# A change to a kernel

A Trainium2 kernel in raw Bass. Each change is traced through the code before it is run; then its result is given, and at the end why.

## The inputs

From the reference program:

~~~python
kernel_name = 'mk_xattn_ffn_d1_seqx_r8_9e84fe'
~~~

The reference program's inputs, by name, type and shape:

~~~text
x: float32 [4, 256, 256]
ctx_1024: float32 [4, 256, 128]
L0_xattn_Wq: float32 [256, 2048]
L0_xattn_Wk: float32 [128, 2048]
L0_xattn_Wv: float32 [128, 2048]
L0_xattn_Wo: float32 [2048, 256]
L0_xattn_gq: float32 [128]
L0_xattn_gk: float32 [128]
L0_ffn_W_fc: float32 [1024, 256]
L0_ffn_W_proj: float32 [256, 1024]
~~~

## The kernel

This version passes the check below. Parts that the changes do not touch are left out, as marked.

~~~python
import math
import concourse.bass as bass
from concourse import mybir
from contextlib import ExitStack
def xattn_ffn(nc, x, ctx, Wq, Wk, Wv, Wo, gq, gk, W_fc, W_proj, out):
    f32 = mybir.dt.float32
    f32r = mybir.dt.float32r
    bf16 = mybir.dt.bfloat16
    ALU = mybir.AluOpType
    ACT = mybir.ActivationFunctionType
    AX = mybir.AxisListType
    P = 128
    B, SQ, DIM = x.shape
    SKV, CD = ctx.shape[1:]
    D = gq.shape[0]
    H = Wq.shape[1] // D
    HID = W_fc.shape[0]
    GROUP = 64
    NT = B * SQ // P
    KC = DIM // P
    HT = HID // P
    HALF = B * SQ // 2
    QT = SQ // P
    KT = SKV // P
    T4 = HALF // P
    PAIRS = H // 2
    STEPS = B * PAIRS
    UT = 2 * KT
    NG = 2 * KC * HID // GROUP
    CHUNKS = 16
    CG = NG // CHUNKS
# ... lines 32 to 36 left out
    out_v = out.rearrange("b (t p) d -> p (b t) d", p=P)
    flat3 = "p a b -> p (a b)"
    es = ExitStack()
    with es:
        def sb(name, shape, dt=f32):
            return es.enter_context(nc.sbuf_tensor(name, shape, dt))
        def sem(name):
            return es.enter_context(nc.semaphore(name))
        xt = sb("xt", [P, NT, DIM])
        ct = sb("ct", [P, NT, CD])
        Wqr = [sb(f"Wqr{i}", [P, KC, 2 * D]) for i in range(2)]
        Wkr = [sb(f"Wkr{i}", [P, 2 * D]) for i in range(2)]
        Wvr = sb("Wvr", [P, H, D])
        Wor = sb("Wor", [P, H, DIM])
# ... lines 51 to 56 left out
        mhalf = sb("mhalf", [P, NT])
        stats = sb("stats", [P, NT, 6])
        mv = sb("mv", [P, NT, 2])
        lnv = sb("lnv", [P, NT])
        rstd = sb("rstd", [P, NT])
        xn = sb("xn", [P, NT, DIM])
        xTh = sb("xTh", [P, B, KC, SQ], f32r)
        xTl = sb("xTl", [P, B, KC, SQ], f32r)
        cTh = sb("cTh", [P, NT, P], f32r)
        cTl = sb("cTl", [P, NT, P], f32r)
        ch = sb("ch", [P, NT, CD], f32r)
        cl = sb("cl", [P, NT, CD], f32r)
        WvT = sb("WvT", [P, H, CD])
        WWh = sb("WWh", [P, H, DIM], f32r)
        WWl = sb("WWl", [P, H, DIM], f32r)
        wb = Wvr[:, :, :].rearrange(flat3).bitcast(bf16).rearrange("p (n k) -> p n k", k=GROUP)
# ... lines 73 to 76 left out
        wt = Wor[:, 0:H // 2, :].rearrange(flat3).bitcast(bf16).rearrange("p (n k) -> p n k", k=GROUP)
        w1b = wt[:, 0:NG // 2, :].rearrange(flat3).rearrange("p (j d) -> p j d", j=HT)
        w2b = wt[:, NG // 2:NG, :].rearrange(flat3).rearrange("p (c h) -> p c h", c=KC)
        w1T = sb("w1T", [P, KC, HID], f32r)
        w2T = sb("w2T", [P, HT, DIM], f32r)
        Wqk = sb("Wqk", [P, 2 * PAIRS * KC * D], f32r)
        Wkh = sb("Wkh", [P, PAIRS, 2 * D], f32r)
        Wkl = sb("Wkl", [P, PAIRS, 2 * D], f32r)
# ... lines 85 to 98 stand in the diff
        Pr = [sb(f"Pr{u}", [P, QT, SKV]) for u in range(2)]
        PTh = [sb(f"PTh{u}", [P, KT, SQ], f32r) for u in range(2)]
        PTl = [sb(f"PTl{u}", [P, KT, SQ], f32r) for u in range(2)]
        Oh = [sb(f"Oh{u}", [P, SQ], f32r) for u in range(2)]
        Ol = [sb(f"Ol{u}", [P, SQ], f32r) for u in range(2)]
        def kept(place, n):
            part = place[:, n * KC * 2 * D:(n + 1) * KC * 2 * D]
            return part.rearrange("p (c n) -> p c n", c=KC)
        homes = [(w1T[:, :, :].rearrange(flat3), 0), (w1T[:, :, :].rearrange(flat3), 2),
                 (w2T[:, :, :].rearrange(flat3), 0), (w2T[:, :, :].rearrange(flat3), 2)]
# ... lines 109 to 111 left out
        fpr = [place.rearrange(flat3).rearrange("p (n k) -> p n k", k=GROUP) for place in (WvT[:, :, :], Wor[:, H // 2:H, :])]
        hr = [qn[:, :, :].rearrange(flat3), kn[:, :, :].rearrange(flat3)]
        h4 = [Wor[:, H // 2 + 2 * n:H // 2 + 2 * n + 2, :].rearrange(flat3) for n in range(3)]
        ha = ct[:, :, :].rearrange(flat3).rearrange("p (g t) -> p g t", g=2)
# ... lines 116 to 121 stand in the diff
            return es.enter_context(nc.psum_tensor(name, [P, 512], f32))
        bA = bank("bA")
        bB = bank("bB")
        bS = [bank("bS0"), bank("bS1")]
        bT = [bank("bT0"), bank("bT1")]
        bO = bank("bO")
        bY = bank("bY")
# ... lines 129 to 136 left out
        s_out = sem("s_out")
# ... lines 138 to 171 left out
        q_done = sem("q_done")
        k_done = sem("k_done")
        sqq_done = sem("sqq_done")
        sqk_done = sem("sqk_done")
        sse_done = sem("sse_done")
        r_done = sem("r_done")
        qn_done = sem("qn_done")
        kn_done = sem("kn_done")
        qt_done = sem("qt_done")
        kt_done = sem("kt_done")
        qh_done = sem("qh_done")
        ql_done = sem("ql_done")
# ... lines 184 to 190 stand in the diff
        pn_done = [sem("pn_done0"), sem("pn_done1")]
        pt_done = [sem("pt_done0"), sem("pt_done1")]
        pth_done = [sem("pth_done0"), sem("pth_done1")]
# ... lines 194 to 204 left out
        rk_done = sem("rk_done")
        f1_done = sem("f1_done")
        hr_act = sem("hr_act")
        hr_dve = sem("hr_dve")
        hs_done = sem("hs_done")
        sh_done = sem("sh_done")
# ... lines 211 to 217 stand in the diff
        yo_done = sem("yo_done")
        WARM = [15, 6]
        wv_banks = [bO, bY, bS[0], bS[1]]
# ... lines 221 to 227 stand in the diff
            return m + sum(m > after for after in FS_AFTER)
        def h_bank(m):
            return turns[h_turn(m) % 4]
        def fs_turn(g):
            return h_turn(FS_AFTER[g]) + 1
        def fs_bank(g):
            return turns[fs_turn(g) % 4]
        RELU_DVE = [m for m in range(2 * HT) if m % 3 == 2 and m > HT - 2]
        relus_act = [sum(k not in RELU_DVE for k in range(m + 1)) for m in range(2 * HT)]
        relus_dve = [sum(k in RELU_DVE for k in range(m + 1)) for m in range(2 * HT)]
        X_CALLS = [(0, bT[0]), (1, bB), (2, bY), (3, bY), (0, bY), (1, bA), (2, bO), (3, bO)]
# ... lines 239 to 241 left out
        C_TILES = [slice(0, KT), slice(KT, KT + 4), slice(KT + 4, NT)]
        def pair(n):
            return 0 <= n < STEPS
# ... lines 245 to 247 left out
        def _(sp):
            def load_k(n):
                if n >= 2:
                    sp.wait_ge(wkl_done, n - 1)
                p = 2 * D * n
                sp.dma_start(Wkr[n % 2][:, :], Wk[:, p:p + 2 * D]).then_inc(s_wk[n % 2], 16)
            def load_q(n):
                if n == 3:
                    sp.wait_ge(wql1_done, 1)
                elif n >= 2:
                    sp.wait_ge(wql_done, max(n - 2, 1))
                p = 2 * D * n
                sp.dma_start(Wqr[n % 2][:, :, :],
                             Wq.rearrange("(c p) n -> p c n", p=P)[:, :, p:p + 2 * D]).then_inc(s_wq[n % 2], 16)
            def load_wv(m):
                hs_ = slice(m * H // 2, (m + 1) * H // 2)
                sp.dma_start(Wvr[:, hs_, :], Wv.rearrange("p (h d) -> p h d", d=D)[:, hs_, :]).then_inc(s_wv[m], 16)
            def load_wo(m):
                hs_ = slice(m * H // 2, (m + 1) * H // 2)
                sp.dma_start(Wor[:, hs_, :], Wo.rearrange("(h p) n -> p h n", p=P)[:, hs_, :]).then_inc(s_wo[m], 16)
            sp.dma_start(xt[:, 0:QT, :], x_v[:, 0:QT, :]).then_inc(s_x[0], 16)
            load_k(0)
            sp.dma_start(ct[:, 0:KT, :], ctx_v[:, 0:KT, :]).then_inc(s_c[0], 16)
            load_q(0)
            sp.dma_start(ct[:, KT:NT, :], ctx_v[:, KT:NT, :]).then_inc(s_c[1], 16)
# ... lines 273 to 280 left out
            sp.dma_start(xt[:, QT:NT, :], x_v[:, QT:NT, :]).then_inc(s_x[1], 16)
            load_k(3)
            load_q(3)
            for n in range(4, PAIRS):
                load_k(n)
                load_q(n)
                if n == 5:
                    sp.wait_ge(ww_done, PAIRS)
                    sp.dma_start(fpr[0].rearrange(flat3).rearrange("p (j d) -> p j d", j=HT),
# ... lines 290 to 299 stand in the diff
            gp.memset(identb[:, :], 0.0).then_inc(s_mem, 1)
            gp.memset(mhalf[:, :], -0.5).then_inc(s_mem, 1)
            gp.memset(ones[:, :], 1.0).then_inc(s_const, 1)
# ... lines 303 to 306 left out
            def ln_rstd(call, b, rows=1):
                s = slice(b * QT, (b + rows) * QT)
                gp.wait_ge(s_lnv, call)
                gp.tensor_tensor(rstd[:, s], lnv[:, s], mhalf[:, 0:QT * rows], ALU.pow).then_inc(s_rstd, 1)
            def ln_norm(b, call, k):
                gp.wait_ge(s_rstd, call)
                t = b * QT + k
                last = gp.tensor_scalar(xn[:, t, :], xt[:, t, :], mv[:, t, 0:1], rstd[:, t:t + 1],
                                        ALU.subtract, ALU.mult)
                if k == QT - 1:
                    last.then_inc(s_xn, 1)
            def split_k_hi(n):
                gp.wait_ge(s_wk[n % 2], 16 * (n // 2 + 1))
                gp.tensor_scalar(Wkh[:, n, :], Wkr[n % 2][:, :], 1.0, 1.0, ALU.mult, ALU.mult).then_inc(wkh_done, 1)
# ... lines 321 to 324 left out
            def split_q_hi(n):
                gp.wait_ge(s_wq[n % 2], 16 * (n // 2 + 1))
                gp.tensor_scalar(Wqh[n], Wqr[n % 2][:, :, :], 1.0, 1.0, ALU.mult, ALU.mult).then_inc(wqh_done, 1)
# ... lines 328 to 332 left out
                gp.tensor_tensor(Wql[n], Wqr[n % 2][:, :, :], Wqh[n].bitcast(f32), ALU.subtract).then_inc(wql_done, 1)
            def norms(n):
                gp.wait_ge(sqk_done, n + 1)
# ... lines 336 to 345 stand in the diff
                    last = gp.tensor_scalar(Pr[u][:, t, :], Pr[u][:, t, :], rs[u][:, t:t + 1], 1.0,
                                            ALU.mult, ALU.mult)
                last.then_inc(pn_done[u], 1)
            def ctx_low(b):
                gp.wait_ge(ch_done, b + 1)
                s = slice(KT * b, KT * (b + 1))
                gp.tensor_tensor(cl[:, s, :], ct[:, s, :], ch[:, s, :].bitcast(f32), ALU.subtract).then_inc(cl_done, 1)
            def ternary(c):
# ... lines 354 to 359 left out
                gp.tensor_tensor(wt[:, CG * c:CG * (c + 1), :], wpos[p][:, :, :],
                                 gsr[p][:, :].unsqueeze(2).broadcast_to([P, CG, GROUP]), ALU.mult).then_inc(t_done, 1)
            def key_norms(n):
# ... lines 363 to 374 stand in the diff
            split_k_lo(0)
            split_q_lo(0)
            key_norms(0)
# ... lines 378 to 385 left out
            for i in range(-1, STEPS):
                if pair(i + 2) and i >= 0:
# ... lines 388 to 395 left out
                if pair(i + 1):
# ... lines 397 to 404 left out
                if pair(i + 1):
# ... lines 406 to 410 left out
            def rsqrt_f(g):
                gp.wait_ge(fv_done, g + 1)
                gp.tensor_tensor(fr[:, g * T4:(g + 1) * T4], fv[:, g * T4:(g + 1) * T4], mhalf[:, 0:T4],
                                 ALU.pow).then_inc(fr_done, 1)
            for m in range(2 * HT - 2):
                g, j = divmod(m, HT)
                gp.wait_ge(h4_done, m + 1)
                if j == 0:
                    gp.tensor_scalar(ha[:, g, :], h4[m % 3], 1.0, 1.0, ALU.mult, ALU.mult).then_inc(ha_done, 1)
                else:
                    gp.wait_ge(ha_done, m)
                    gp.tensor_tensor(ha[:, g, :], ha[:, g, :], h4[m % 3], ALU.add).then_inc(ha_done, 1)
                if m == 2:
                    ln_rstd(2 * B, B - 1)
# ... lines 425 to 430 stand in the diff
            act.dma_start(gkt[:, :], gk.rearrange("(p o) -> p o", o=1)).then_inc(s_g, 16)
            def ctx_hi(n, src):
                act.wait_ge(ct_turned, n + 1)
                s = C_TILES[n]
                act.activation(cTh[:, s, :].rearrange(flat3), src, ACT.Copy).then_inc(cth_done, 1)
            def ctx_copy(b):
                s = slice(KT * b, KT * (b + 1))
                act.activation(ch[:, s, :], ct[:, s, :], ACT.Copy).then_inc(ch_done, 1)
            def x_hi(call):
                b, src = X_CALLS[call - 1]
                act.wait_ge(x_turned, call)
                act.activation(xTh[:, b, :, :].rearrange(flat3), src[:, :], ACT.Copy).then_inc(xh_done, 1)
            def square_k(n):
# ... lines 444 to 447 left out
                    act.wait_ge(sse_done, n)
                for j in range(UT):
                    last = act.activation(sqj[:, UT + j, :], bB[:, j * D:(j + 1) * D], ACT.Square,
# ... lines 451 to 461 stand in the diff
                act.wait_ge(qt_done, n + 1)
                if n >= 1:
                    act.wait_ge(s_done[1], n)
                act.activation(qh[:, :, :].rearrange(flat3), bT[0][:, :], ACT.Copy).then_inc(qh_done, 1)
            def k_hi(n):
                act.wait_ge(kt_done, n + 1)
                act.activation(kh[:, :, :].rearrange(flat3), bT[1][:, :], ACT.Copy, scale=gg[:, 0:1]).then_inc(kh_done, 1)
            def exps(n, u):
                act.wait_ge(nb_done[u], n + 1)
                if n >= 1:
# ... lines 472 to 479 stand in the diff
                if n >= 1:
                    act.wait_ge(av_done[u], n)
                act.activation(PTh[u][:, :, :].rearrange(flat3), bT[u][:, :], ACT.Copy).then_inc(pth_done[u], 1)
            def o_hi(n, u):
# ... lines 484 to 486 left out
                act.activation(Oh[u][:, :], bO[:, u * SQ:(u + 1) * SQ], ACT.Copy).then_inc(oh_done[u], 1)
            def ternary(c):
                half, k = divmod(c, CHUNKS // 2)
                act.wait_ge(s_ffn[half], 16)
                act.activation(wb[:, CG * c:CG * (c + 1), :].rearrange(flat3),
                               fpr[half][:, CG * k:CG * (k + 1), :].rearrange(flat3), ACT.Copy, scale=2.0).then_inc(t_wb, 1)
            def wv_copy(n):
                act.wait_ge(wv_turned, n + 1)
                act.activation(WvT[:, 4 * n:4 * n + 4, :].rearrange(flat3), wv_banks[n][:, :], ACT.Copy).then_inc(wvt_done, 1)
            def ww_hi(n):
                act.wait_ge(ww_done, n + 1)
                act.activation(WWh[:, 2 * n:2 * n + 2, :].rearrange(flat3), ww_banks[n][:, :],
                               ACT.Copy).then_inc(wwh_done, 1)
            def weights(n):
                act.wait_ge(w_turned, n + 1)
                act.activation((w1T[:, n, :] if n < 2 else w2T[:, 4 * (n - 2):4 * (n - 2) + 4, :].rearrange(flat3)),
                               wt_banks[n][:, :].bitcast(bf16), ACT.Copy).then_inc(wT_act, 1)
            def relu(m):
# ... lines 505 to 507 left out
                act.activation(hr[m % 2], h_bank(m)[:, :], ACT.Relu).then_inc(hr_act, 1)
            def hidden(m):
                g, j = divmod(m, HT)
# ... lines 511 to 517 stand in the diff
                if m >= 3:
                    act.wait_ge(ha_done, m - 2)
                act.activation(h4[m % 3], bank_[:, :], ACT.Square).then_inc(h4_done, 1)
            act.wait_ge(s_const, 3)
            act.activation(sqj[:, 0, 0:1], ones[:, :], ACT.Exp).then_inc(s_table, 1)
            ctx_hi(0, bS[0][:, 0:KT * P])
            act.wait_ge(s_wq[0], 16)
            act.activation(Wqh[0], Wqr[0][:, :, :], ACT.Copy).then_inc(wqh0_done, 1)
            x_hi(1)
            act.wait_ge(s_table, 1)
            square_k(0)
            ctx_copy(0)
# ... lines 530 to 540 stand in the diff
                    k_hi(i + 1)
                if pair(i + 2):
                    square_k(i + 2)
                if pair(i - 1):
# ... lines 545 to 550 left out
                if pair(i):
# ... lines 552 to 556 left out
                if pair(i):
                    p_hi(i, 1)
                if pair(i + 1):
# ... lines 560 to 562 left out
                if pair(i):
# ... lines 564 to 570 left out
                if pair(i + 2):
                    q_hi(i + 2)
                if i in X_AT:
                    x_hi(X_AT[i])
                if pair(i + 1):
# ... lines 576 to 578 left out
                if pair(i + 3):
# ... lines 580 to 588 left out
            for m in range(1, 2 * HT):
                hidden(m)
                if m == 1:
                    x_hi(7)
                if m + 2 < 2 * HT and m + 2 not in RELU_DVE:
# ... lines 594 to 599 stand in the diff
                pe.matmul(dst, sth, mvh, start=start, stop=False, **kw)
                pe.matmul(dst, sth, mvl, start=False, stop=False, **kw)
                return pe.matmul(dst, stl, mvh, start=False, stop=stop, **kw)
            def turn_ctx(n, dst):
                s = C_TILES[n]
                for t in range(s.start, s.stop):
                    last = pe.transpose(dst[:, (t - s.start) * P:(t - s.start + 1) * P], ct[:, t, :], ident[:, :])
                last.then_inc(ct_turned, 1)
            def turn_x(call):
                b, dst = X_CALLS[call - 1]
                pe.wait_ge(s_xn, call)
                for c in range(KC):
                    for t in range(QT):
                        last = pe.transpose(dst[:, (QT * c + t) * P:(QT * c + t + 1) * P],
                                            xn[:, QT * b + t, c * P:(c + 1) * P], ident[:, :])
                last.then_inc(x_turned, 1)
            def keys(n):
# ... lines 617 to 620 left out
                if n - 3 in X_AT and X_CALLS[X_AT[n - 3] - 1][1] is bB:
                    pe.wait_ge(xl_done, X_AT[n - 3])
                if n >= 1:
                    pe.wait_ge(kn_done, n)
                for t in range(KT):
                    last = three(bB[:, t * 2 * D:(t + 1) * 2 * D], cTh[:, KT * b + t, :], cTl[:, KT * b + t, :],
                                 Wkh[:, n % PAIRS, :], Wkl[:, n % PAIRS, :], True, True)
                last.then_inc(k_done, 1)
            def queries(n):
                b = n // PAIRS
                if n == 1:
                    pe.wait_ge(wql1_done, 1)
                else:
                    pe.wait_ge(wql_done, min(max(n, 1), PAIRS - 1))
                if n % PAIRS == 0:
                    pe.wait_ge(xl_done, b + 1)
                if n >= 1:
                    pe.wait_ge(qn_done, n)
                for t in range(QT):
                    s = slice(t * P, (t + 1) * P)
                    for c in range(KC):
                        last = three(bA[:, t * 2 * D:(t + 1) * 2 * D], xTh[:, b, c, s], xTl[:, b, c, s],
                                     Wqh[n % PAIRS][:, c, :], Wql[n % PAIRS][:, c, :], c == 0, c == KC - 1)
                last.then_inc(q_done, 1)
            def turn_q(n):
                pe.wait_ge(qn_done, n + 1)
                if n == 0:
                    pe.wait_ge(xl_done, 1)
                if n >= 2:
                    pe.wait_ge(ptl_done[0], n - 1)
                for t in range(QT):
                    for u in range(2):
                        last = pe.transpose(bT[0][:, u * SQ + t * P:u * SQ + (t + 1) * P], qn[:, 2 * t + u, :], ident[:, :])
                last.then_inc(qt_done, 1)
            def turn_k(n):
                pe.wait_ge(kn_done, n + 1)
# ... lines 657 to 664 left out
            def scores(n, u):
# ... lines 666 to 668 left out
                if n == 0:
                    pe.wait_ge(wvt_done, H // 4)
                if n >= 1:
                    pe.wait_ge(exp_done[u], n)
                for t in range(QT):
                    s = slice(t * P, (t + 1) * P)
                    last = three(bS[u][:, t * SKV:(t + 1) * SKV], qh[:, u, s], ql[:, u, s], kh[:, u, :], kl[:, u, :],
                                 True, True)
                last.then_inc(s_done[u], 1)
            def turn_p(n, u):
# ... lines 679 to 681 left out
                for t in range(QT):
# ... lines 683 to 686 left out
            def attend(n, u):
                b, p = divmod(n, PAIRS)
# ... lines 689 to 697 left out
                for k in range(KT):
                    last = three(bO[:, u * SQ:(u + 1) * SQ], ch[:, KT * b + k, :], cl[:, KT * b + k, :],
                                 PTh[u][:, k, :], PTl[u][:, k, :], k == 0, k == KT - 1)
                last.then_inc(av_done[u], 1)
            def project(n, u):
                b, p = divmod(n, PAIRS)
# ... lines 704 to 710 left out
                for t in range(QT):
                    s = slice(t * P, (t + 1) * P)
                    last = three(bY[:, t * DIM:(t + 1) * DIM], Oh[u][:, s], Ol[u][:, s],
                                 WWh[:, 2 * p + u, :], WWl[:, 2 * p + u, :],
                                 first and t == 0, False, skip_group_check=True)
# ... lines 716 to 722 left out
            def wv_wo(n):
# ... lines 724 to 730 left out
                for t in range(2):
                    last = pe.matmul(ww_banks[n][:, t * DIM:(t + 1) * DIM], WvT[:, 2 * n + t, :],
                                     Wor[:, 2 * n + t, :], start=True, stop=True)
                last.then_inc(ww_done, 1)
            def turn_w(n):
                if n == 0:
                    pe.wait_ge(t_done, CHUNKS)
                    pe.wait_ge(kn_done, STEPS)
# ... lines 739 to 744 left out
                dst = wt_banks[n][:, :].bitcast(bf16)
                for t in range(8):
                    if n < 2:
                        src = w1b[:, t, n * P:(n + 1) * P]
                    else:
                        j, c = 4 * (n - 2) + t // 2, t % 2
                        src = w2b[:, c, j * P:(j + 1) * P]
                    last = pe.transpose(dst[:, t * P:(t + 1) * P], src, identb[:, :])
                last.then_inc(w_turned, 1)
            def h_free(turn):
                m = turn - 4 - sum(turn - 4 >= fs_turn(g) for g in range(2))
                if turn - 4 == fs_turn(0):
                    pe.wait_ge(fv_done, 1)
                else:
                    pe.wait_ge(sl_done, m + 1)
            def up(m):
                g, j = divmod(m, HT)
# ... lines 762 to 772 left out
                if m >= 4:
                    h_free(h_turn(m))
                dst = h_bank(m)[:, :].rearrange("p (r t) -> p r t", r=2)
                for c in range(KC):
                    w = w1T[:, c, j * P:(j + 1) * P]
                    pe.matmul(dst, w, xTh[:, 2 * g:2 * g + 2, c, :], start=c == 0, stop=False)
                    last = pe.matmul(dst, w, xTl[:, 2 * g:2 * g + 2, c, :], start=False, stop=c == KC - 1)
                last.then_inc(f1_done, 1)
            pe.wait_ge(s_const, 3)
            for n in range(sum(WARM)):
                if n == WARM[0]:
                    pe.wait_ge(s_c[0], 16)
                    turn_ctx(0, bS[0][:, 0:KT * P])
                pe.transpose(bA[:, 0:P], ident[:, :], ident[:, :])
# ... lines 787 to 789 left out
            turn_ctx(1, bS[1])
            turn_ctx(2, bS[0][:, KT * P:2 * KT * P])
            queries(0)
# ... lines 793 to 804 stand in the diff
                    attend(i - 1, 1)
                if i == STEPS - 2:
                    turn_w(1)
                if pair(i):
                    turn_p(i, 0)
                if pair(i - 1):
# ... lines 811 to 813 left out
                if pair(i + 1):
# ... lines 815 to 817 left out
                if pair(i):
                    turn_p(i, 1)
                if pair(i - 1):
                    project(i - 1, 1)
                if pair(i + 1):
# ... lines 823 to 831 left out
                if pair(i):
# ... lines 833 to 837 left out
                if pair(i + 2):
                    turn_q(i + 2)
                if i == 4:
                    pe.wait_ge(kn_done, i + 3)
                    turn_x(X_AT[i])
                if i == STEPS - 3:
                    pe.wait_ge(qn_done, STEPS)
# ... lines 845 to 848 left out
                if pair(i + 3):
                    queries(i + 3)
# ... lines 851 to 853 left out
                if pair(i + 2):
                    turn_k(i + 2)
                if i == -1:
                    wv_wo(3)
# ... lines 858 to 863 stand in the diff
                if m == 0:
                    pe.wait_ge(wT_dve, 2)
                    for u in range(2):
# ... lines 867 to 880 stand in the diff
                    last = pe.matmul(fs_bank(g)[:, col:col + 1], part[:, t * P:(t + 1) * P], ones[:, :],
                                     start=first and t == 0, stop=False, skip_group_check=True)
                if final:
                    last.then_inc(fs_done, 1)
            attend(STEPS - 1, 1)
            up(2)
            project(STEPS - 1, 0)
            up(3)
# ... lines 889 to 895 stand in the diff
                if m == 3:
                    pe.wait_ge(xl_done, 7)
                    turn_x(8)
                if m == FS_AFTER[0] - 3:
                    h_free(fs_turn(0))
                    pe.wait_ge(ha_done, HT)
# ... lines 902 to 915 stand in the diff
                for t in range(b * QT, (b + rows) * QT):
                    last = dve.bn_stats(stats[:, t, :], xt[:, t, :])
                last.then_inc(s_st, 1)
            def ln_second(b, call, rows=1):
                dve.wait_ge(s_st, call)
                for t in range(b * QT, (b + rows) * QT):
# ... lines 922 to 924 left out
                s = slice(b * QT, (b + rows) * QT)
                dve.tensor_scalar(lnv[:, s], mv[:, s, 1], EPS, None, ALU.add).then_inc(s_lnv, 1)
            def ln_norm(b, call):
                dve.wait_ge(s_rstd, call)
                for t in range(b * QT, (b + 1) * QT):
                    last = dve.tensor_scalar(xn[:, t, :], xt[:, t, :], mv[:, t, 0:1], rstd[:, t:t + 1],
                                             ALU.subtract, ALU.mult)
                last.then_inc(s_xn, 1)
            def low(dst, src, hi):
                return dve.tensor_tensor(dst, src, hi.bitcast(f32), ALU.subtract)
            def ctx_lo(n, src):
                dve.wait_ge(cth_done, n + 1)
                s = C_TILES[n]
                low(cTl[:, s, :].rearrange(flat3), src, cTh[:, s, :].rearrange(flat3)).then_inc(ctl_done, 1)
            def x_lo(call):
# ... lines 940 to 960 stand in the diff
            def k_lo(n):
                dve.wait_ge(kh_done, n + 1)
                dve.scalar_tensor_tensor(kl[:, :, :].rearrange(flat3), bT[1][:, :], gg[:, 0:1],
                                         kh[:, :, :].rearrange(flat3).bitcast(f32),
# ... lines 965 to 977 stand in the diff
                    dve.wait_ge(pn_done[u], n)
                dve.reciprocal(rs[u][:, :], su[u][:, :]).then_inc(rec_done[u], 1)
            def p_lo(n, u):
                dve.wait_ge(pth_done[u], n + 1)
                low(PTl[u][:, :, :].rearrange(flat3), bT[u][:, :], PTh[u][:, :, :].rearrange(flat3)).then_inc(ptl_done[u], 1)
            def o_lo(n, u):
                dve.wait_ge(oh_done[u], n + 1)
                low(Ol[u][:, :], bO[:, u * SQ:(u + 1) * SQ], Oh[u][:, :]).then_inc(ol_done[u], 1)
            def t_scale(c):
                w2x = wb[:, CG * c:CG * (c + 1), :]
                dve.wait_ge(t_wb, c + 1)
                dve.tensor_reduce(gsum[:, :], w2x, AX.X, ALU.add, apply_absolute_value=True).then_inc(t_sum, 1)
# ... lines 990 to 992 left out
                dve.tensor_scalar(gsr[c % 2][:, :], gsum[:, :], 0.5 / GROUP, CLIP, ALU.mult, ALU.max).then_inc(t_scr, 1)
            def t_compare(c):
                w2x = wb[:, CG * c:CG * (c + 1), :]
                scale = gsr[c % 2][:, :].unsqueeze(2).broadcast_to([P, CG, GROUP])
                dve.wait_ge(t_scr, c + 1)
                dve.tensor_tensor(wpos[c % 2][:, :, :], w2x, scale, ALU.is_gt)
                dve.scalar_tensor_tensor(wneg[c % 2][:, :, :], w2x, -1.0, scale, ALU.mult, ALU.is_gt).then_inc(t_pn, 1)
            def residual(b):
                dve.wait_ge(y_done, 2 * PAIRS * (b + 1))
                dst = xt[:, QT * b:QT * (b + 1), :].rearrange(flat3)
                dve.tensor_tensor(dst, bY[:, :], dst, ALU.add).then_inc(x1_done, 1)
            def ww_lo(n):
                dve.wait_ge(wwh_done, n + 1)
                s = slice(2 * n, 2 * n + 2)
                low(WWl[:, s, :].rearrange(flat3), ww_banks[n][:, :], WWh[:, s, :].rearrange(flat3)).then_inc(wwl_done, 1)
            def weights(n):
                dve.wait_ge(w_turned, n + 1)
                dve.tensor_copy((w1T[:, n, :] if n < 2 else w2T[:, 4 * (n - 2):4 * (n - 2) + 4, :].rearrange(flat3)),
                                wt_banks[n][:, :].bitcast(bf16)).then_inc(wT_dve, 1)
            def relu(m):
                dve.wait_ge(f1_done, m + 1)
                dve.wait_ge(hs_done, m - 1)
                dve.tensor_scalar(hr[m % 2], h_bank(m)[:, :], 0.0, None, ALU.max).then_inc(hr_dve, 1)
            def relu_square(m):
                if m in RELU_DVE:
                    dve.wait_ge(hr_dve, relus_dve[m])
                else:
                    dve.wait_ge(hr_act, relus_act[m])
                u = h_bank(m)[:, :]
# ... lines 1022 to 1041 stand in the diff
            ln_norm(0, 1)
            ctx_lo(0, bS[0][:, 0:KT * P])
            dve.wait_ge(s_g, 32)
            dve.scalar_tensor_tensor(gg[:, :], gqt[:, :], math.sqrt(D), gkt[:, :], ALU.mult, ALU.mult).then_inc(s_gg, 1)
# ... lines 1046 to 1060 stand in the diff
                if pair(i - 1):
                    o_lo(i - 1, 1)
                if i == STEPS - 2:
                    weights(1)
                if i == 0:
                    ww_lo(3)
                    ww_lo(4)
                if pair(i + 1):
                    maxes(i + 1, 0)
                if pair(i):
# ... lines 1071 to 1076 stand in the diff
                    maxes(i + 1, 1)
                if i == 0:
                    ww_lo(6)
                if pair(i + 1):
                    recip(i + 1, 0)
                if pair(i + 2):
                    k_norm(i + 2)
                if pair(i):
                    p_lo(i, 1)
                    o_lo(i, 0)
                if i == -1:
                    ww_lo(0)
                    ww_lo(1)
# ... lines 1090 to 1097 stand in the diff
                    recip(i + 1, 1)
                if i == 0:
                    ww_lo(7)
                if i - 1 in T_AT:
# ... lines 1102 to 1135 left out
            for m in range(3, 2 * HT):
                if m + 1 in RELU_DVE:
                    relu(m + 1)
                if m + 1 < 2 * HT:
                    relu_square(m + 1)
                hidden_lo(m)
                if m == 3:
                    ln_norm(B - 1, 2 * B)
                if m == 4:
# ... lines 1145 to 1157 stand in the diff
    import numpy as np
    import concourse.bacc as bacc
    from concourse import mybir
# ... lines 1161 to 1171 left out
~~~

## The check

Each version is built for the chip and then run in the instruction-level simulator with its race detector on. The run must end, and the outputs must be finite and agree with the reference within bounds. A version can fail by a data race, a semaphore race, a deadlock, NaN or inf, wrong values, a read of memory that it has not written, or a refusal by the build. The simulator fills memory that was never written with NaN and refuses most reads of bytes that still belong to an earlier tile.

## Change 1, to the kernel above

~~~diff
--- before.py
+++ after.py
@@ -85,14 +85,13 @@
         sqj = sb("sqj", [P, 2 * UT, D], bf16)
         ss = sb("ss", [P, 2 * UT])
         sse = sb("sse", [P, 2 * UT])
-        rr = [sb(f"rr{i}", [P, 2 * UT]) for i in range(2)]
+        rr = sb("rr", [P, 2 * UT])
         qn = sb("qn", [P, UT, D])
         kn = sb("kn", [P, UT, D])
         qh = sb("qh", [P, 2, SQ], f32r)
         ql = sb("ql", [P, 2, SQ], f32r)
         kh = sb("kh", [P, 2, SKV], f32r)
         kl = sb("kl", [P, 2, SKV], f32r)
-        mx = [sb(f"mx{u}", [P, QT]) for u in range(2)]
         nb = [sb(f"nb{u}", [P, QT]) for u in range(2)]
         su = [sb(f"su{u}", [P, QT]) for u in range(2)]
         rs = [sb(f"rs{u}", [P, QT]) for u in range(2)]
@@ -116,6 +115,7 @@
         fv = sb("fv", [P, NT])
         fr = sb("fr", [P, NT])
         yo = xn
+        fin = hr[0][:, 0:DIM]
         sTh = WWh[:, :, :].rearrange(flat3).rearrange("p (j t) -> p j t", j=HT)
         sTl = WWl[:, :, :].rearrange(flat3).rearrange("p (j t) -> p j t", j=HT)
         def bank(name):
@@ -184,7 +184,6 @@
         kh_done = sem("kh_done")
         kl_done = sem("kl_done")
         s_done = [sem("s_done0"), sem("s_done1")]
-        mx_done = [sem("mx_done0"), sem("mx_done1")]
         nb_done = [sem("nb_done0"), sem("nb_done1")]
         exp_done = [sem("exp_done0"), sem("exp_done1")]
         rec_done = [sem("rec_done0"), sem("rec_done1")]
@@ -211,7 +210,10 @@
         sl_done = sem("sl_done")
         h4_done = sem("h4_done")
         ha_done = sem("ha_done")
-        f2_done = [sem("f2_done0"), sem("f2_done1")]
+        f2_done = sem("f2_done")
+        ft_done = sem("ft_done")
+        fin_done = sem("fin_done")
+        yo_pool = sem("yo_pool")
         fs_done = sem("fs_done")
         fv_done = sem("fv_done")
         fr_done = sem("fr_done")
@@ -221,7 +223,7 @@
         ww_banks = [bO, bY, bT[1], bO, bY, bO, bY, bY]
         WW_FREE = [0, 0, 0, 1, 2, 4, 5, 7]
         wt_banks = [bB, bA, bB, bA]
-        f_banks = [[bS[0], bS[1]], [bO, bY]]
+        f_tiles = [[(bS[t // 2], t % 2) for t in range(T4)], [([bO, bY][t % 2], t // 2) for t in range(T4)]]
         FS_AFTER = [13, 15]
         turns = [bB, bA, bT[0], bT[1]]
         def h_turn(m):
@@ -290,10 +292,16 @@
                                  W_fc.rearrange("(j p) d -> p j d", p=P)).then_inc(s_ffn[0], 16)
             sp.dma_start(fpr[1].rearrange(flat3).rearrange("p (t h) -> p t h", t=KC),
                          W_proj.rearrange("(t p) h -> p t h", p=P)).then_inc(s_ffn[1], 16)
-            for n in range(NT // 2):
+            for n in range(T4 // 2):
                 sp.wait_ge(yo_done, n + 1)
                 sp.dma_start(out_v[:, 2 * n:2 * n + 2, :], yo[:, 2 * n:2 * n + 2, :]).then_inc(s_out, 16)
-            sp.wait_ge(s_out, 16 * NT // 2)
+            for t in (1, 2, 0, 3):
+                if t == 0:
+                    sp.wait_ge(yo_pool, 1)
+                else:
+                    sp.wait_ge(yo_done, T4 // 2 + t)
+                sp.dma_start(out_v[:, T4 + t, :], yo[:, T4 + t, :]).then_inc(s_out, 16)
+            sp.wait_ge(s_out, 16 * (T4 // 2 + T4))
         @block.gpsimd
         def _(gp):
             gp.memset(ident[:, :], 0.0).then_inc(s_mem, 1)
@@ -336,10 +344,10 @@
                 gp.wait_ge(sqq_done, n + 1)
                 gp.tensor_scalar(sse[:, :], ss[:, :], EPS * D, None, ALU.add).then_inc(sse_done, 1)
                 gp.wait_ge(sse_done, n + 1)
-                for u in range(2):
-                    gp.wait_ge(exp_done[u], n - 1)
-                gp.wait_ge(kn_done, n - 1)
-                gp.tensor_tensor(rr[n % 2][:, :], sse[:, :], mhalf[:, 0:2 * UT], ALU.pow).then_inc(r_done, 1)
+                if n >= 1:
+                    gp.wait_ge(qn_done, n)
+                    gp.wait_ge(kn_done, n)
+                gp.tensor_tensor(rr[:, :], sse[:, :], mhalf[:, 0:2 * UT], ALU.pow).then_inc(r_done, 1)
             def norm_p(n, u):
                 gp.wait_ge(rec_done[u], n + 1)
                 for t in range(QT):
@@ -363,12 +371,16 @@
                 gp.wait_ge(sqk_done, n + 1)
                 gp.tensor_scalar(sse[:, UT:2 * UT], ss[:, UT:2 * UT], EPS * D, None, ALU.add).then_inc(ssek_done, 1)
                 gp.wait_ge(ssek_done, n + 1)
-                gp.tensor_tensor(rr[n][:, UT:2 * UT], sse[:, UT:2 * UT], mhalf[:, 0:UT], ALU.pow).then_inc(rk_done, 1)
+                if n >= 1:
+                    gp.wait_ge(kn_done, n)
+                gp.tensor_tensor(rr[:, UT:2 * UT], sse[:, UT:2 * UT], mhalf[:, 0:UT], ALU.pow).then_inc(rk_done, 1)
             def query_norms(n):
                 gp.wait_ge(sqq_done, n + 1)
                 gp.tensor_scalar(sse[:, 0:UT], ss[:, 0:UT], EPS * D, None, ALU.add).then_inc(sse_done, 1)
                 gp.wait_ge(sse_done, n + 1)
-                gp.tensor_tensor(rr[n][:, 0:UT], sse[:, 0:UT], mhalf[:, 0:UT], ALU.pow).then_inc(r_done, 1)
+                if n >= 1:
+                    gp.wait_ge(qn_done, n)
+                gp.tensor_tensor(rr[:, 0:UT], sse[:, 0:UT], mhalf[:, 0:UT], ALU.pow).then_inc(r_done, 1)
             split_k_hi(0)
             ln_rstd(1, 0)
             gp.wait_ge(s_xn, 1)
@@ -425,6 +437,8 @@
                 if m == HT + 3:
                     rsqrt_f(0)
             rsqrt_f(1)
+            gp.wait_ge(fin_done, 1)
+            gp.tensor_tensor(yo[:, T4, :], fin, xt[:, T4, :], ALU.add).then_inc(yo_pool, 1)
         @block.scalar
         def _(act):
             act.dma_start(gqt[:, :], gq.rearrange("(p o) -> p o", o=1)).then_inc(s_g, 16)
@@ -451,11 +465,11 @@
                                           accum_out=ss[:, UT + j:UT + j + 1])
                 last.then_inc(sqk_done, 1)
             def square_q(n):
-                act.wait_ge(qn_done, n + 1)
+                act.wait_ge(q_done, n + 1)
                 if n >= 1:
                     act.wait_ge(sse_done, n)
                 for j in range(UT):
-                    last = act.activation(sqj[:, j, :], qn[:, j, :], ACT.Square,
+                    last = act.activation(sqj[:, j, :], bA[:, j * D:(j + 1) * D], ACT.Square,
                                           accum_out=ss[:, j:j + 1])
                 last.then_inc(sqq_done, 1)
             def q_hi(n):
@@ -472,8 +486,7 @@
                     act.wait_ge(pt_done[u], n)
                 for t in range(QT):
                     last = act.activation(Pr[u][:, t, :], bS[u][:, t * SKV:(t + 1) * SKV], ACT.Exp,
-                                          bias=nb[u][:, t:t + 1], scale=rr[n % 2][:, 2 * t + u:2 * t + u + 1],
-                                          accum_out=su[u][:, t:t + 1])
+                                          bias=nb[u][:, t:t + 1], scale=1.0, accum_out=su[u][:, t:t + 1])
                 last.then_inc(exp_done[u], 1)
             def p_hi(n, u):
                 act.wait_ge(pt_done[u], n + 1)
@@ -511,7 +524,7 @@
                 bank_ = h_bank(m)
                 act.wait_ge(hs_done, m + 1)
                 if g == 1:
-                    act.wait_ge(f2_done[1], j + 1)
+                    act.wait_ge(f2_done, j + 1)
                 else:
                     act.wait_ge(y_done, 2 * (STEPS - HT + 1 + j))
                 act.activation(sTh[:, j, :], bank_[:, :], ACT.Copy).then_inc(sh_done, 1)
@@ -530,11 +543,13 @@
             ctx_hi(1, bS[1][:, :])
             ctx_hi(2, bS[0][:, KT * P:2 * KT * P])
             square_q(0)
-            q_hi(0)
+            wv_copy(0)
             act.wait_ge(s_gg, 1)
             k_hi(0)
-            for n in range(H // 4):
-                wv_copy(n)
+            wv_copy(1)
+            wv_copy(2)
+            wv_copy(3)
+            q_hi(0)
             square_q(1)
             for i in range(-1, STEPS):
                 if pair(i + 1) and i >= 0:
@@ -594,6 +609,10 @@
                     relu(m + 2)
                 if m == 4:
                     x_hi(8)
+            act.wait_ge(fr_done, 2)
+            act.wait_ge(ft_done, 1)
+            src, at = f_tiles[1][0]
+            act.activation(fin, src[:, at * DIM:(at + 1) * DIM], ACT.Copy, scale=fr[:, T4:T4 + 1]).then_inc(fin_done, 1)
         @block.tensor
         def _(pe):
             def three(dst, sth, stl, mvh, mvl, start, stop, **kw):
@@ -793,12 +812,12 @@
             pe.wait_ge(s_wv[0], 16)
             turn_wv(0)
             turn_wv(1)
-            turn_q(0)
             turn_k(0)
-            queries(1)
             pe.wait_ge(s_wv[1], 16)
             turn_wv(2)
             turn_wv(3)
+            turn_q(0)
+            queries(1)
             keys(1)
             for i in range(-1, STEPS):
                 if pair(i - 1):
@@ -858,6 +877,13 @@
                     wv_wo(4)
                 if i == STEPS - 3:
                     turn_w(0)
+            def down_tile(m, t):
+                g, j = divmod(m, HT)
+                bank_, at = f_tiles[g][t]
+                for part in (sTh, sTl):
+                    last = pe.matmul(bank_[:, at * DIM:(at + 1) * DIM], part[:, j, t * P:(t + 1) * P], w2T[:, j, :],
+                                     start=j == 0 and at == 0 and part is sTh, stop=False, skip_group_check=True)
+                return last
             def down(m):
                 g, j = divmod(m, HT)
                 pe.wait_ge(sl_done, m + 1)
@@ -867,14 +893,9 @@
                         pe.wait_ge(exp_done[u], STEPS)
                 if m == HT:
                     pe.wait_ge(x1_done, B)
-                for half in range(2):
-                    for t in range(2):
-                        dst = f_banks[g][half][:, t * DIM:(t + 1) * DIM]
-                        s = slice((2 * half + t) * P, (2 * half + t + 1) * P)
-                        for part in (sTh, sTl):
-                            last = pe.matmul(dst, part[:, j, s], w2T[:, j, :], start=j == 0 and t == 0 and part is sTh,
-                                             stop=False, skip_group_check=True)
-                    last.then_inc(f2_done[half], 1)
+                for t in range(T4):
+                    last = down_tile(m, t)
+                last.then_inc(f2_done, 1)
             def sums_f(g, part, first, final):
                 for t in range(T4):
                     col = g * T4 + t
@@ -889,7 +910,11 @@
             project(STEPS - 1, 1)
             pe.wait_ge(ol_done[1], STEPS)
             turn_x(7)
-            for m in range(2 * HT):
+            for m in range(2 * HT - 2):
+                if m == 2 * HT - 3:
+                    h_free(fs_turn(1))
+                    pe.wait_ge(ha_done, 2 * HT - 2)
+                    sums_f(1, ha[:, 1, :], True, False)
                 down(m)
                 if m + 4 <= FS_AFTER[0]:
                     up(m + 4)
@@ -902,14 +927,14 @@
                     sums_f(0, ha[:, 0, :], True, True)
                 if FS_AFTER[0] - 3 < m < 2 * HT - 3:
                     up(m + 3)
-                if m == 2 * HT - 3:
-                    h_free(fs_turn(1))
-                    pe.wait_ge(ha_done, 2 * HT - 2)
-                    sums_f(1, ha[:, 1, :], True, False)
-                    pe.wait_ge(h4_done, 2 * HT - 1)
-                    sums_f(1, h4[(2 * HT - 2) % 3], False, False)
-                    pe.wait_ge(h4_done, 2 * HT)
-                    sums_f(1, h4[(2 * HT - 1) % 3], False, True)
+            pe.wait_ge(h4_done, 2 * HT - 1)
+            sums_f(1, h4[(2 * HT - 2) % 3], False, False)
+            pe.wait_ge(h4_done, 2 * HT)
+            sums_f(1, h4[(2 * HT - 1) % 3], False, True)
+            pe.wait_ge(sl_done, 2 * HT)
+            for t in range(T4):
+                down_tile(2 * HT - 2, t)
+                down_tile(2 * HT - 1, t).then_inc(ft_done, 1)
         @block.vector
         def _(dve):
             def ln_first(b, rows=1):
@@ -940,21 +965,19 @@
                 b, src = X_CALLS[call - 1]
                 dve.wait_ge(xh_done, call)
                 low(xTl[:, b, :, :].rearrange(flat3), src[:, :], xTh[:, b, :, :].rearrange(flat3)).then_inc(xl_done, 1)
-            def q_copy(n):
-                dve.wait_ge(q_done, n + 1)
+            def q_norm(n):
+                dve.wait_ge(r_done, n + 1)
                 if n >= 1:
                     dve.wait_ge(qt_done, n)
-                    dve.wait_ge(sqq_done, n)
-                dve.tensor_copy(qn[:, :, :].rearrange(flat3), bA[:, :]).then_inc(qn_done, 1)
+                dve.tensor_tensor(qn[:, :, :], bA[:, :].rearrange("p (t d) -> p t d", t=UT),
+                                  rr[:, 0:UT].unsqueeze(2).broadcast_to([P, UT, D]), ALU.mult).then_inc(qn_done, 1)
             def k_norm(n):
                 if n < 2:
                     dve.wait_ge(rk_done, n + 1)
-                else:
-                    dve.wait_ge(r_done, n + 1)
                 if n >= 1:
                     dve.wait_ge(kt_done, n)
                 dve.tensor_tensor(kn[:, :, :], bB[:, :].rearrange("p (t d) -> p t d", t=UT),
-                                  rr[n % 2][:, UT:2 * UT].unsqueeze(2).broadcast_to([P, UT, D]), ALU.mult).then_inc(kn_done, 1)
+                                  rr[:, UT:2 * UT].unsqueeze(2).broadcast_to([P, UT, D]), ALU.mult).then_inc(kn_done, 1)
             def q_lo(n):
                 dve.wait_ge(qh_done, n + 1)
                 low(ql[:, :, :].rearrange(flat3), bT[0][:, :], qh[:, :, :].rearrange(flat3)).then_inc(ql_done, 1)
@@ -965,13 +988,8 @@
                                          ALU.mult, ALU.subtract).then_inc(kl_done, 1)
             def maxes(n, u):
                 dve.wait_ge(s_done[u], n + 1)
-                dve.tensor_reduce(mx[u][:, :], bS[u][:, :].rearrange("p (t k) -> p t k", t=QT), AX.X,
-                                  ALU.max, negate=True).then_inc(mx_done[u], 1)
-                dve.wait_ge(r_done, n + 1)
-                dve.wait_ge(mx_done[u], n + 1)
-                dve.tensor_tensor(nb[u][:, :], mx[u][:, :],
-                                  rr[n % 2][:, 0:UT].rearrange("p (t u) -> p t u", u=2)[:, :, u],
-                                  ALU.mult).then_inc(nb_done[u], 1)
+                dve.tensor_reduce(nb[u][:, :], bS[u][:, :].rearrange("p (t k) -> p t k", t=QT), AX.X,
+                                  ALU.max, negate=True).then_inc(nb_done[u], 1)
             def recip(n, u):
                 dve.wait_ge(exp_done[u], n + 1)
                 if n >= 1:
@@ -1022,20 +1040,23 @@
                 dve.tensor_tensor(u, u, hr[m % 2], ALU.mult).then_inc(hs_done, 1)
             def hidden_lo(m):
                 dve.wait_ge(sh_done, m + 1)
-                dve.wait_ge(h4_done, m + 1)
+                if m < 2 * HT - 1:
+                    dve.wait_ge(h4_done, m + 1)
                 low(sTl[:, m % HT, :], h_bank(m)[:, :], sTh[:, m % HT, :]).then_inc(sl_done, 1)
             def mean_square(g):
                 dve.wait_ge(fs_done, g + 1)
                 dve.tensor_scalar(fv[:, g * T4:(g + 1) * T4], fs_bank(g)[:, g * T4:(g + 1) * T4], 1.0 / HID, EPS_F,
                                   ALU.mult, ALU.add).then_inc(fv_done, 1)
-            def finish(g, half):
-                dve.wait_ge(fr_done, g + 1)
-                dve.wait_ge(f2_done[half], HT * (g + 1))
-                for t in range(2):
-                    src = f_banks[g][half][:, t * DIM:(t + 1) * DIM]
-                    n = g * T4 + 2 * half + t
-                    last = dve.scalar_tensor_tensor(yo[:, n, :], src, fr[:, n:n + 1], xt[:, n, :], ALU.mult, ALU.add)
-                last.then_inc(yo_done, 1)
+            def finish_tile(g, t):
+                src, at = f_tiles[g][t]
+                n = g * T4 + t
+                return dve.scalar_tensor_tensor(yo[:, n, :], src[:, at * DIM:(at + 1) * DIM], fr[:, n:n + 1], xt[:, n, :],
+                                                ALU.mult, ALU.add)
+            def finish_first(half):
+                dve.wait_ge(fr_done, 1)
+                dve.wait_ge(f2_done, HT)
+                finish_tile(0, 2 * half)
+                finish_tile(0, 2 * half + 1).then_inc(yo_done, 1)
             dve.wait_ge(s_x[0], 16)
             ln_first(0)
             ln_second(0, 1)
@@ -1046,15 +1067,14 @@
             x_lo(1)
             ctx_lo(1, bS[1][:, :])
             ctx_lo(2, bS[0][:, KT * P:2 * KT * P])
-            q_copy(0)
             k_norm(0)
             dve.wait_ge(s_wq[1], 16)
             dve.tensor_copy(Wqh[1], Wqr[1][:, :, :]).then_inc(wqh1_done, 1)
             dve.wait_ge(wqh1_done, 1)
             dve.tensor_tensor(Wql[1], Wqr[1][:, :, :], Wqh[1].bitcast(f32), ALU.subtract).then_inc(wql1_done, 1)
+            q_norm(0)
+            k_lo(0)
             q_lo(0)
-            k_lo(0)
-            q_copy(1)
             for i in range(-1, STEPS):
                 if pair(i + 1) and i >= 0:
                     k_lo(i + 1)
@@ -1071,6 +1091,8 @@
                     p_lo(i, 0)
                 if i == 0:
                     ww_lo(5)
+                if pair(i + 2):
+                    q_norm(i + 2)
                 if i > 0 and i % PAIRS == 0:
                     residual(i // PAIRS - 1)
                 if pair(i + 1):
@@ -1090,8 +1112,6 @@
                     ww_lo(2)
                 if pair(i + 2):
                     q_lo(i + 2)
-                if pair(i + 3):
-                    q_copy(i + 3)
                 if i in X_AT:
                     x_lo(X_AT[i])
                 if pair(i + 1):
@@ -1145,13 +1165,13 @@
                     x_lo(8)
                 if m == FS_AFTER[0] - 2:
                     mean_square(0)
-                if m == FS_AFTER[0]:
-                    finish(0, 0)
-                if m == FS_AFTER[0] + 1:
-                    finish(0, 1)
+            finish_first(0)
             mean_square(1)
-            finish(1, 0)
-            finish(1, 1)
+            finish_first(1)
+            dve.wait_ge(fr_done, 2)
+            for t in range(1, T4):
+                dve.wait_ge(ft_done, t + 1)
+                finish_tile(1, t).then_inc(yo_done, 1)
 _INS = ['x', 'ctx_1024', 'L0_xattn_Wq', 'L0_xattn_Wk', 'L0_xattn_Wv', 'L0_xattn_Wo', 'L0_xattn_gq', 'L0_xattn_gk',
         'L0_ffn_W_fc', 'L0_ffn_W_proj']
 def kernel(**inputs):
~~~

### Trace

1. Hunks in order.
- Buffers: `rr` becomes one [P, 2*UT] tile; `mx` goes. `fin` aliases `hr[0][:, 0:DIM]`.
- Semaphores: `mx_done` goes; `f2_done` becomes single; `ft_done`, `fin_done`, `yo_pool` are new.
- `f_banks` becomes `f_tiles`. Group 0: bS0, bS0, bS1, bS1. Group 1: (bO,0), (bY,0), (bO,1), (bY,1).
- SP: stores 2 pairs, then 4 single tiles; final `s_out` count changes.
- Pool: the norm functions wait on `qn_done`/`kn_done` before writing `rr`; a last add writes `yo[:, T4]`.
- ACT: `square_q` reads bA; `exps` uses scale 1.0; `hidden` waits on `f2_done`; the prologue is reordered; a last activation writes `fin`.
- PE: prologue order, `down_tile`, the `down` loop shortened to 2*HT-2, new tail.
- DVE: `q_norm` replaces `q_copy`; `k_norm` loses its `r_done` wait; `maxes` writes `nb`; `hidden_lo` drops `h4_done` for the last m; `finish_*` is rewritten.

2. Can `rr` be overwritten while read? `norms(n)` waits `qn_done >= n` and `kn_done >= n`, so `q_norm(n-1)` and `k_norm(n-1)` have read it. `exps` no longer reads it. For n=1, `key_norms` and `query_norms` guard their own halves. For n>=2, `k_norm(n)` follows `q_norm(n)` in the DVE stream, and `q_norm` waited `r_done >= n+1`. Closed.

3. Bank bA: `square_q(n)` waits `q_done`. `q_norm(n)` waits `r_done`, which follows `sqq_done`, so the two readers are ordered. `queries(n+1)` waits `qn_done >= n+1`. Tile `qn` is rewritten after `qt_done >= n`. Its last `square_q` reader is gone, so the removed `sqq_done` wait is unneeded.

4. Is the arithmetic unchanged? Column j of `rr` is 2t+u, and bA holds t*2D+u*D, the same j. Scaling q before the scores and using scale 1.0 in Exp gives the same exponent. `nb` is the negated maximum of the scaled scores. Its WAR closes because `scores(n,u)` waits `exp_done[u] >= n` before `s_done` lets `maxes` run.

5. Prologue cycles? PE: turn_wv(0), turn_wv(1), turn_k(0), turn_wv(2), turn_wv(3), turn_q(0). ACT: square_q(0), wv_copy(0), k_hi(0), wv_copy(1..3), q_hi(0). DVE: k_norm(0), split of Wq[1], q_norm(0), k_lo(0), q_lo(0). `turn_k(0)` needs `k_norm(0)`; `turn_q(0)` needs `q_norm(0)`, hence `query_norms(0)`, hence `square_q(0)`. Each comes earlier in its stream. The Pool calls of `query_norms` are in left-out lines, so their position is not shown; no printed line makes a cycle.

6. Steady loop, i=0: DVE `q_norm(2)` needs `r_done >= 3`. That needs `square_q(2)`, `square_k(2)`, `qn_done >= 2` and `kn_done >= 2`, the last two from DVE i=-1. At i=STEPS-3, `q_norm(STEPS-1)` precedes `q_lo(STEPS-1)`, and PE then takes bA for a turn only after `qn_done >= STEPS`. No cycle is seen.

7. Counts at the end. With NT=8, T4=4, HT=8, KC=2, DIM=256: `yo_done` gets 2 from `finish_first` and 3 from tiles 1..3, total 5. SP waits 1, 2, 3, 4, `yo_pool` 1, then 5. Six DMAs give 96 = 16*(2+4). `f2_done` reaches 14; `hidden(15)` needs 8.

8. `down` at m=13: `h_free(fs_turn(1))` has turn 17, so it waits `sl_done >= 14`. `ha_done >= 14` needs `hidden(13)`, which needs `f2_done >= 6`. `up(14)` and `up(15)` are issued at m=11 and m=12. No deadlock. Start flags: bO at t=0 and bY at t=1, both with at==0; the at==1 tiles come later and overwrite on clear bits. Values hold.

9. `fin` aliases `hr[0]`, last read by `relu_square(14)`. `ft_done` follows `sl_done >= 16`, which is later on DVE. `yo[:, T4]` aliases `xn`, read by `turn_x(7)`, earlier on PE than `ft_done`. `fr` reaches ACT through `fr_done >= 2`. Closed.

10. Last hidden tile: `hidden(15)` on ACT runs Copy with `sh_done`, then Square of the same `bank_`. `h_turn(15)` is 16, bank bB. DVE `hidden_lo(15)` now waits only `sh_done >= 16` and reads bB. Nothing orders it with the Square. These are two reads, so the bytes are not hurt by ordinary RAW/WAR rules, but the Trainium skill's PSUM page says a ScalarE read and a VectorE read on one bank and quadrant at once raise `PSUM_COLLISION` and can return wrong data.

11. Final tiles: PE runs without a pause
`for t in range(T4): down_tile(2 * HT - 2, t); down_tile(2 * HT - 1, t).then_inc(ft_done, 1)`.
Tile 0 writes bO columns 0:256, tile 1 bY 0:256, tile 2 bO 256:512, tile 3 bY 256:512.
ACT reads bO 0:256 after `ft_done >= 1` and `fr_done >= 2`. DVE reads bY 0:256 after `ft_done >= 2`.
Does anything hold tile 2 until ACT has read tile 0? Its only waits are `sl_done` before the loop, so no. Tile 3 against DVE's tile 1 is the same.
Could `fr_done` delay the readers past all of PE's writes? It depends on `fs_done`, incremented before these matmuls, then one DVE and one Pool operation. No dependency joins it to tile 2 or 3, so any overlap would be luck of timing.
The bytes are disjoint, yet the bank and all four quadrants are shared. The PSUM page states that a TensorE write and a reader collide even at disjoint columns. The old code released each bank only after its last write, through `f2_done[half]`; alternating the banks separates neighbours t and t+1 but not t and t+2.

12. Group 0 is safe: `finish_first` waits `f2_done >= 8`, and later `down` calls write only bO and bY.

13. Weighing. Normalisation, counts, aliases and values hold. Two places lack bank ordering: PE tiles 2 and 3 against the ACT and DVE reads of tiles 0 and 1 in bO and bY, and the ACT Square against `hidden_lo(15)` in bB. The bB pair is met first in the stream. If only overlapping bytes counted, the version would pass. The forecast is an unordered PSUM bank conflict.

Verdict before the run: it fails with a data race (chance of passing: 42 in 100).

### Result

The version failed with a data race.

~~~text
PsumBankConflict: PSUM bank conflict (core 0): DVE READ(bB) and the earlier Activation READ(bB) both use PSUM bank 1, partitions 0-31, and nothing orders them: the earlier instruction is Activation instruction #670 and engine DVE is only synchronized with Activation instructions through #669.
Prior Instruction I-2136 : ACT Activation wait:S[ha_done]>=13 out=[dt.float32@Wor_set+2048:[[4096, 128], [1, 512]]] in=[dt.float32@bB_set:[[512, 128], [1, 512]], 0, 1, 0] func=ActivationFunctionType.Square  update:S[h4_done]++1
Current Instruction I-6725 : DVE TensorTensor wait:S[sh_done]>=16 out=[dt.float32r@WWl_set+3584:[[4096, 128], [1, 512]]] in=[dt.float32@bB_set:[[512, 128], [1, 512]], dt.float32@WWh_set+3584:[[4096, 128], [1, 512]]] op=AluOpType.subtract  update:S[sl_done]++1
  Fil
~~~

## Trying a fix

Step 10 found it: Activation #670, the Square on bB updating `h4_done`, is unordered with `hidden_lo(15)`, which waits only `sh_done>=16`. DVE must wait for `h4_done` again. Step 11's slip in bO and bY needs PE to wait for the readers of tiles 0 and 1.

~~~diff
--- before.py
+++ after.py
@@ -934,4 +934,8 @@
             pe.wait_ge(sl_done, 2 * HT)
             for t in range(T4):
+                if t == 2:
+                    pe.wait_ge(fin_done, 1)
+                if t == 3:
+                    pe.wait_ge(yo_done, T4 // 2 + 1)
                 down_tile(2 * HT - 2, t)
                 down_tile(2 * HT - 1, t).then_inc(ft_done, 1)
@@ -1041,6 +1045,5 @@
             def hidden_lo(m):
                 dve.wait_ge(sh_done, m + 1)
-                if m < 2 * HT - 1:
-                    dve.wait_ge(h4_done, m + 1)
+                dve.wait_ge(h4_done, m + 1)
                 low(sTl[:, m % HT, :], h_bank(m)[:, :], sTh[:, m % HT, :]).then_inc(sl_done, 1)
             def mean_square(g):
~~~

`h4_done >= 16` orders the Square before `hidden_lo(15)`. `fin_done` holds tile 2 until ACT has read bO, and `yo_done >= 3` holds tile 3 until DVE has read bY; `ft_done >= 3` then orders DVE behind ACT in bO. The new waits could make a cycle, but `fr_done >= 2` rests on `fs_done`, incremented earlier on PE, and tiles 0 and 1 are released first. A hidden tail fault is the remaining risk. Chance of passing: 90 in 100.

The patched version passed the check.

The run confirms that the patched version builds and passes in the simulator; it was not run on a chip. The patch cures the printed conflict. The PE waits went in with it, so no run shows that bO and bY would have been reported without them. It gives up the early `hidden_lo(15)` and the overlap of tiles 2 and 3 with the reads of tiles 0 and 1; per-tile release stays.

## Why change 1 failed

The rule is the PSUM page's: two engines are kept apart per bank and 32-partition quadrant, reads against reads included. Before the change, `dve.wait_ge(h4_done, m + 1)` protected `h_bank(m)` for every m, bB at m = 15, and `f2_done[half]`, incremented after both tiles of a bank, protected bO and bY. A chip would be harmed too when the two bB reads overlap: the page gives ScalarE-read with VectorE-read as raising `PSUM_COLLISION`, mostly with wrong data for the readers.

The trace in hindsight. The forecast of the trace was right, and step 10 decided it.

Step 13 is false where it says "Two places lack bank ordering". There is a third: ACT reads tile 0 in bO for `fin`, while DVE's `finish_tile(1, 2)` reads bO after `ft_done >= 3` without a wait for `fin_done`. In the patched version PE waits for `fin_done` before it writes tile 2, so `ft_done >= 3` covers that pair too.

The failing run settles that the checker objects to two unordered reads. It did not report the PE writes against readers of step 11. Step 5 rested partly on left-out Pool lines.

To carry over. When a wait between two engines is dropped because both only read, or because their bytes are disjoint, check whether both touch one PSUM bank in the same quadrant. If they do, something must still order the two accesses; a semaphore that an earlier instruction of the other engine increments does not cover its later access.
